# A change to a kernel

A Trainium2 kernel in raw Bass. Each change is traced through the code before it is run; then its result is given, and at the end why.

## The inputs

The reference program's inputs, by name, type and shape:

~~~text
L0_attn_x: float32 [16, 512, 128]
L0_attn_qkv_w: float32 [384, 128]
L0_attn_qkv_b: float32 [384]
L0_attn_proj_w: float32 [128, 128]
L0_attn_proj_b: float32 [128]
L0_ffn_router_w: float32 [160, 128]
L0_ffn_expert_bias: float32 [160]
L0_ffn_w_gate: float32 [160, 64, 128]
L0_ffn_w_down: float32 [160, 128, 64]
L0_ffn_w_gate_shared: float32 [64, 128]
L0_ffn_w_down_shared: float32 [128, 64]
L0_c: float32 [16, 128]
L0_wmod: float32 [128, 768]
~~~

## The kernel

This version passes the check below. Parts that the changes do not touch are left out, as marked.

~~~python
from contextlib import ExitStack
import concourse.bass as bass
import concourse.mybir as mybir
from concourse.alu_op_type import AluOpType as ALU
F32, BF16, I32, U32 = mybir.dt.float32, mybir.dt.bfloat16, mybir.dt.int32, mybir.dt.uint32
ACT = mybir.ActivationFunctionType
AX = mybir.AxisListType
P = 128
NB, S, D = 16, 512, 128
NT = S // P
H, HD = 16, 8
NE, TOPK, INTER = 160, 8, 64
NPAGE = NE + NB * S * TOPK // P
GRP = 4
NGRP = NPAGE // GRP
PCOL = -(-NPAGE // P)
SLOTS = 8
MAXROW = 48
Q_RUNS = ((0, (0, 0, 0)), (3, (1, 1)), (5, (2,)))
K_RUNS = ((0, (0, 1, 2)), (3, (0, 1)), (5, (0,)))
EPS = 1e-5
# ... lines 22 to 32 stand in the diff
    def done(self, ins, name):
        assert self.names[self.k % len(self.names)] == name, (name, self.names[self.k % len(self.names)])
        self.k += 1
        ins.then_inc(self.sem, 1)
    def wait(self, eng, name, n):
        wait(eng, self.sem, n * len(self.names) + self.names.index(name) + 1)
def wait(eng, sem, value):
    if not isinstance(value, int) or value > 0:
        eng.wait_ge(sem, value)
    if not isinstance(value, int) and eng.engine == mybir.EngineType.SP:
        apart(eng)
def apart(eng):
    eng.nop(nofuse=True)
def merge(*streams):
    timed = []
    for order, (steps, start, end, *lag) in enumerate(streams):
        share = (end - start) / len(steps)
        for k, step in enumerate(steps):
            for j, (name, f) in enumerate(step.items()):
                at = start + share * (k + 0.5 + j * (lag[0] if lag else 0.9) / max(len(step) - 1, 1))
                timed.append((at, order, k, j, {name: f}))
    return [t[-1] for t in sorted(timed, key=lambda t: t[:4])]
def run(eng_name, eng, steps):
    for step in steps:
        if eng_name in step:
            step[eng_name](eng)
def build(nc, x, wts, bvec, brow, wexp, wds, const, constb, out):
    with ExitStack() as ctx:
        def sb(name, shape, dt=F32):
            return ctx.enter_context(nc.sbuf_tensor(name, shape, dt))
        def sem(name):
# ... lines 64 to 71 stand in the diff
        w_all = sb("w_all", [P, nw])
        col = {}
        at = 0
# ... lines 75 to 82 left out
        wds_sb = sb("wds_sb", [INTER, D])
        c_all = sb("c_all", [P, const.shape[1]])
        cosT, sinT = c_all[:, 0:S], c_all[:, S:2 * S]
# ... lines 86 to 93 stand in the diff
        masked = sb("masked", [P, 2, S], BF16)
        ones_row = sb("ones_row", [1, P])
# ... lines 96 to 101 left out
        mod = sb("mod", [P, 6, NB])
# ... lines 103 to 107 left out
        vh = sb("vh", [P, NB, S])
        qm = sb("qm", [P, 2, 2, S], BF16)
        km = sb("km", [P, 2, 2, S], BF16)
        qe = sb("qe", [P, 2, 2, S], BF16)
        ke = sb("ke", [P, 2, 2, S], BF16)
# ... lines 113 to 116 left out
        var = sb("var", [P, NT])
        rstd = sb("rstd", [P, NT])
        xn = sb("xn", [P, NT, D])
        hT = sb("hT", [P, S])
        rot_a = sb("rot_a", [P, S])
        rot_b = sb("rot_b", [P, S])
        full = sb("full", [P, S])
        rest = sb("rest", [P, S])
# ... lines 125 to 129 left out
        oT = sb("oT", [P, 2, S])
# ... lines 131 to 133 left out
        onT, att = on_att[:, 0, :], on_att[:, 1, :]
        stat2 = sb("stat2", [P, NT, 6])
        mv2 = sb("mv2", [P, NT, 2])
        var2 = sb("var2", [P, NT])
# ... lines 138 to 155 stand in the diff
            .rearrange("p (k e) -> p k e", k=TOPK)
        page_bc = sb("page_bc", [P, 2, NE])
# ... lines 158 to 168 left out
        bank = [ctx.enter_context(nc.psum_tensor(f"bank{i}", [P, 512], F32)) for i in range(8)]
        MX, ST, PV, MA, MB = bank[0:2], bank[2:5], bank[5], bank[6], bank[7]
        s_const, s_x, s_zero, s_set, s_zfill, s_rest = (
            sem(n) for n in ("s_const", "s_x", "s_zero", "s_set", "s_zfill", "s_rest"))
        s_modd, s_modp, s_moda = sem("s_modd"), sem("s_modp"), sem("s_moda")
        pre_d = Events(sem("pre_d"), ["stats", "aggr", "var", "xn", "q_a", "q_b", "q", "k_a", "k_b", "k", "v"])
        pre_g = Events(sem("pre_g"), ["rstd", "q_rest", "q_3", "k_rest", "k_3"])
        pre_a = Events(sem("pre_a"), ["hT", "q_1", "q_2", "k_1", "k_2"])
        pre_p = Events(sem("pre_p"), ["T", "q_a", "q_b", "k_a", "k_b", "v"])
        s_store = {"q": sem("s_store_q"), "k": sem("s_store_k")}
        s_mxp, s_mxd = sem("s_mxp"), sem("s_mxd")
        fin_d = Events(sem("fin_d"), ["m1", "rest", "m2", "m3"])
        s_finp, s_fina, s_mstore = sem("s_finp"), sem("s_fina"), sem("s_mstore")
        s_ldm = [sem(f"s_ldm{c}") for c in range(4)]
        s_lde = [sem(f"s_lde{c}") for c in range(4)]
        s_exp, s_exa = sem("s_exp"), sem("s_exa")
# ... lines 185 to 201 stand in the diff
                            src[:, :].rearrange("p (o t) -> p o t", o=1).broadcast_to([P, 2, S])).then_inc(s_rest, 16)
        setup = [
            {"sp": lambda e: [
                e.dma_start(xr[:, 0:NT, :], x[0].rearrange("(t p) d -> p t d", p=P)).then_inc(s_x, 16),
                e.dma_start(w_all[:, :], wts).then_inc(s_const, 16),
                e.dma_start(c_all[:, :], const).then_inc(s_const, 16),
# ... lines 208 to 215 left out
            {"pool": lambda e: [
# ... lines 217 to 219 left out
             "dve": lambda e: [
                e.memset(zerob[:, :], 0.0).then_inc(s_set, 1),
                e.memset(oneb[:, :], 1.0).then_inc(s_set, 1),
                e.memset(mhalf[:, :], -0.5).then_inc(s_set, 1),
                e.memset(ones_row[:, :], 1.0).then_inc(s_set, 1),
                e.memset(zero_row[:, :], 0.0).then_inc(s_set, 1),
                e.memset(fill[:, :], 0.0).then_inc(s_set, 1),
# ... lines 227 to 237 stand in the diff
                               e.tensor_scalar(sig_c[:, :], sig_c[:, :], 1.0, None, ALU.add).then_inc(s_modd, 1),
# ... lines 239 to 241 left out
                               e.tensor_tensor(silu_c[:, :], sig_c[:, :], col["cT"], ALU.mult).then_inc(s_modd, 1)]},
# ... lines 243 to 261 left out
        def xtile(n, t):
            return xr[:, bass.ds(n * NT + t, 1), :].rearrange("p o d -> p (o d)")
        def seq(n):
            return xr[:, bass.ds(n * NT, NT), :]
# ... lines 266 to 271 left out
        ZG = 4
        Z0 = (NE // GRP + S * TOPK // P // GRP) // ZG
# ... lines 274 to 280 stand in the diff
        def clears(n):
            return [{"sp": lambda e, z=z: clear(e, n * ZN + (Z0 - ZN + z))} for z in range(ZN)]
# ... lines 283 to 298 left out
                pre_d.done(e.tensor_scalar(var[:, :], mv[:, :, 1], EPS, None, ALU.add), "var")
# ... lines 300 to 525 left out
        def pair(*units):
            def pe(e):
                for begin, product, _, _ in units:
                    begin(e)
                    product(e, 0)
                for k in range(1, 4):
                    for _, product, n, _ in units:
                        if k < n:
                            product(e, k)
            return pe
# ... lines 536 to 557 left out
                def take(e):
                    e.wait_ge(s_pv, 4 * n + c + 1)
                    wait(e, s_ot, 4 * n + c - 1)
                    e.activation(oT[:, c % 2, :], PV[:, :], ACT.Identity).then_inc(s_ov, 1)
# ... lines 562 to 582 left out
        def core(ne, nm):
# ... lines 584 to 599 left out
            while todo_m or todo_e:
# ... lines 601 to 608 left out
                step = {"pe": pair(*units_m, *units_e)}
# ... lines 610 to 618 left out
                    steps.extend(exp_loads(nm, (0,)))
# ... lines 620 to 626 stand in the diff
            e.indirect_dma_start(
                out=pages, in_=h2[:, t, :], in_offset=None,
                out_offset=bass.IndirectOffsetOnAxis(ap=pos_s[:, t * TOPK + k:t * TOPK + k + 1], axis=0),
            ).then_inc(s_scat, 16)
        def post(n):
            steps = []
            P_, A_, D_, G_ = post_p, post_a, post_d, post_g
# ... lines 634 to 647 left out
            def gate(e):
                P_.wait(e, "proj", n)
                A_.done(e.activation(att, MB[:, :], ACT.Identity, bias=ga_bp[:, bass.ds(n, 1)],
                                     scale=mcol(2, n)), "att")
# ... lines 652 to 659 left out
                D_.done(e.tensor_tensor(seq(n), seq(n), MB[:, :].rearrange("p (t d) -> p t d", d=D), ALU.add), "x1")
# ... lines 661 to 672 left out
                D_.done(e.tensor_scalar(var2[:, :], mv2[:, :, 1], EPS, None, ALU.add), "var")
# ... lines 674 to 712 left out
            def top(e):
                A_.wait(e, "log1", n)
                apart(e)
# ... lines 716 to 728 stand in the diff
            def choose(e):
                D_.wait(e, "cut", n)
                P_.wait(e, "z1", n - 1)
                D_.done(e.tensor_scalar(chosen[:, :, :], logit_cut[:, :, :], NEG, None, ALU.is_equal), "chosen")
            def count(e):
                D_.wait(e, "chosen", n)
# ... lines 735 to 741 stand in the diff
                A_.done(e.activation(sg[:, :, :], v8[:, :, :], ACT.Exp, scale=-1.0), "sig")
            def weigh(e):
                A_.wait(e, "sig", n)
# ... lines 745 to 833 left out
            def back(e):
                D_.wait(e, "zs1", n)
                for t in range(NT):
                    last = e.transpose(MB[:, t * P:(t + 1) * P], h2T[:, t * P:(t + 1) * P], ident)
                P_.done(last, "h2")
# ... lines 839 to 858 stand in the diff
            return [{"pool": lambda e, t=t, k=k: scatter(e, n, t, k)} for t in range(NT) for k in range(TOPK)]
        def turn_a(i, ex_=True, pre_=True, mx_=True, post_=True, scat_=True):
# ... lines 861 to 880 left out
                streams.append((scatters(i - 2), 0.0, 0.8))
# ... lines 882 to 907 stand in the diff
                e.wait_ge(s_ends, 16 * NB),
                wait(e, s_pv, 4 * NB),
# ... lines 910 to 916 stand in the diff
                                 page_no[:, c:c + 1], 0.0, ALU.is_le, ALU.add,
                                 accum_out=small[:, 1, c:c + 1]) for c in range(PCOL)][-1].then_inc(s_tabd, 1),
                e.wait_ge(s_tabd, 1),
                e.scalar_tensor_tensor(out=small[:, 2, :], in0=small[:, 1, :], scalar=-float(NE), in1=small[:, 0, :],
                                       op0=ALU.mult, op1=ALU.add).then_inc(s_tabd, 1),
                e.tensor_scalar(small[:, 3, :], page_no, float(NE), None, ALU.is_lt).then_inc(s_tabd, 1),
                e.wait_ge(s_tabd, 3),
# ... lines 924 to 927 left out
                e.tensor_tensor(small[:, 0, :], small[:, 0, :], small[:, 2, :], ALU.add).then_inc(s_tabd, 1),
                e.wait_ge(s_tabd, 6),
                e.tensor_scalar(table_i[:, :], small[:, 0, :], float(P), float((NE - 1) * P), ALU.mult, ALU.min)
                 .then_inc(s_tabd, 1)]},
            {"sp": lambda e: [
                e.wait_ge(s_tabd, 7),
                e.dma_start(table_d.rearrange("(c p) -> p c", p=P), table_i[:, :],
# ... lines 935 to 1022 stand in the diff
                        last = e.matmul(GT[g % 2][half:half + 64, (j // 2) * P:(j // 2 + 1) * P],
                                        w_in[:, g, j, 0:INTER], x_T[g % 2][:, j * P:(j + 1) * P],
                                        start=True, stop=True)
                    last.then_inc(s_G, 1)
                def silu(e, G=G - 1, g=(g - 1) % 4):
                    e.wait_ge(s_G, G + 1)
                    wait(e, s_Y, G - 1)
                    e.activation(h_g[g % 2], GT[g % 2][:, 0:2 * P], ACT.Silu).then_inc(s_H, 1)
                def down(e, G=G - 2, g=(g - 2) % 4):
                    e.wait_ge(s_H, G + 1)
                    wait(e, s_YD, G - 1)
                    wait(e, s_YA, G - 1)
                    for j in range(GRP):
                        half = 64 * (j % 2)
                        last = e.matmul(YP[g % 2][j % 2][:, (j // 2) * D:(j // 2 + 1) * D],
                                        h_g[g % 2][half:half + 64, (j // 2) * P:(j // 2 + 1) * P],
                                        w_in[half:half + 64, g, j, INTER:WROW], start=True, stop=True)
# ... lines 1040 to 1054 stand in the diff
                if not (first and g < 2):
                    pe.append(down)
                    dve.append(lambda e, f=y_out: f(e, 0, s_YD))
                    act.append(lambda e, f=y_out: f(e, 1, s_YA))
                if not (first and g < 1) and not (end and g > 0):
                    pe.append(gate)
# ... lines 1061 to 1169 stand in the diff
                run(name, e, turn_a(-2, ex_=False, mx_=False, post_=False, scat_=False))
                run(name, e, turn_a(-1, ex_=False, post_=False, scat_=False))
                run(name, e, turn_a(0, post_=False, scat_=False))
                run(name, e, turn_a(1, scat_=False))
                with e.Fori(2, NB - 2) as i:
                    run(name, e, turn_a(i))
                run(name, e, turn_a(NB - 2, pre_=False))
                run(name, e, turn_a(NB - 1, pre_=False, mx_=False))
# ... lines 1178 to 1204 stand in the diff
        block.gpsimd(program("pool"))
        block.tensor(program("pe"))
        block.vector(program("dve"))
        block.scalar(program("act"))
def kernel(L0_attn_x, L0_attn_qkv_w, L0_attn_qkv_b, L0_attn_proj_w, L0_attn_proj_b, L0_ffn_router_w,
# ... lines 1210 to 1217 left out
    h2, par, d = np.arange(8), np.arange(2), np.arange(HD)
# ... lines 1219 to 1222 left out
    wts = np.concatenate([
# ... lines 1224 to 1227 left out
    wexp = np.concatenate([wg, np.concatenate([wd, wd], axis=1)], axis=2).reshape(NE * P, WROW)
    freqs = (1.0 / 10000.0 ** (np.arange(HD // 2, dtype=np.float32) / np.float32(HD // 2))).astype(np.float32)
    angle = np.arange(S, dtype=np.float32)[:, None] * freqs[None, :]
    dd = order % HD
# ... lines 1232 to 1241 stand in the diff
    constb = np.concatenate([np.eye(P), (r < c) + TAKEN * (r == c), np.ones((P, P)), pick_lo, np.roll(pick_lo, P // 2, axis=1), np.tile(late, (2, 1)),
                             np.zeros((P, S - P)),
# ... lines 1244 to 1253 left out
~~~

## The check

Each version is built for the chip and then run in the instruction-level simulator with its race detector on. The run must end, and the outputs must be finite and agree with the reference within bounds. A version can fail by a data race, a semaphore race, a deadlock, NaN or inf, wrong values, a read of memory that it has not written, or a refusal by the build. The simulator fills memory that was never written with NaN and refuses most reads of bytes that still belong to an earlier tile.

## Change 1, to the kernel above

~~~diff
--- before.py
+++ after.py
@@ -22,11 +22,11 @@
 SCALE = 1.0 / HD ** 0.5
 NEG = -3.0e38
 WROW = INTER + D
-BASE, IDS, WTS = D, D + 1, D + 1 + TOPK
-ROW = WTS + TOPK
 TAKEN = float(2 ** 18)
-TAKERS = NB * S * TOPK
-FREE = 4 * GRP * P
+TILES = 8
+BPT = 7
+BODIES = 4
+LONE = NGRP // 4 - BPT * BODIES
 class Events:
     def __init__(self, sem, names):
         self.sem, self.names, self.k = sem, names, 0
@@ -64,8 +64,8 @@
             return ctx.enter_context(nc.semaphore(name))
         qd = nc.dram_tensor("q_stacks", (NB, 2, 64, 8 * S), BF16, kind="Internal").ap()
         kd = nc.dram_tensor("k_stacks", (NB, 2, 64, 8 * S), BF16, kind="Internal").ap()
-        pages = nc.dram_tensor("pages", (NPAGE * P, ROW), F32, kind="Internal").ap()
-        results = nc.dram_tensor("results", (TAKERS + FREE, D), F32, kind="Internal").ap()
+        pages = nc.dram_tensor("pages", (NPAGE * P, D), F32, kind="Internal").ap()
+        results = nc.dram_tensor("results", (NPAGE * P, D), F32, kind="Internal").ap()
         ends_d = nc.dram_tensor("page_ends", (1, NB * NE), F32, kind="Internal").ap()
         table_d = nc.dram_tensor("page_table", (PCOL * P,), I32, kind="Internal").ap()
         nw = wts.shape[1]
@@ -86,8 +86,6 @@
         ident = c_all[:, 2 * S:2 * S + P]
         iota_e = c_all[:, 2 * S + P:2 * S + P + NE]
         page_no = c_all[:, 2 * S + P + NE:2 * S + P + NE + PCOL]
-        o_ = 2 * S + P + NE + PCOL
-        row_0, row_free = c_all[:, o_:o_ + NT], c_all[:, o_ + NT:o_ + NT + GRP]
         cb_all = sb("cb_all", [P, 10 * P], BF16)
         identb, upper, onesb, pick_lo, pick_hi, late = (cb_all[:, i * P:(i + 1) * P] for i in range(6))
         mask_w = cb_all[:, 6 * P:10 * P]
@@ -138,18 +136,18 @@
         rstd2 = sb("rstd2", [P, NT])
         xn2 = sb("xn2", [P, NT, D])
         h2T = sb("h2T", [P, S])
-        h2 = sb("h2", [P, NT, ROW])
+        h2 = sb("h2", [P, NT, D])
         logit = sb("logit", [P, NT, NE])
-        free_rows = sb("free_rows", [P, GRP, ROW])
+        free_rows = sb("free_rows", [P, GRP, D])
         logit_cut = on_att[:, :, :].rearrange("p a t -> p (a t)")[:, 0:NT * NE].rearrange("p (t k) -> p t k", k=NE)
         chosen = sb("chosen", [P, NT, NE], BF16)
         v8 = sb("v8", [P, NT, TOPK])
-        i8 = sb("i8", [P, NT, TOPK], U32)
         pos8 = sb("pos8", [P, NT, TOPK])
-        row_of = sb("row_of", [P, NT])
         sg = sb("sg", [P, NT, TOPK])
         sg_sum = sb("sg_sum", [P, NT])
         pos_s = sb("pos_s", [P, NT * TOPK], U32)
+        pos_all = sb("pos_all", [P, NB, NT * TOPK], U32)
+        wts_all = sb("wts_all", [P, NB, NT * TOPK])
         step_p = sb("step_p", [P, 2, NE])
         place = xn2[:, :, :].rearrange("p t d -> p (t d)")[:, 0:2 * NE].rearrange("p (t k) -> p t k", k=NE)
         junk = on_att[:, :, :].rearrange("p a t -> p (a t)").bitcast(BF16)[:, 0:TOPK * NE] \
@@ -185,17 +183,16 @@
         s_pv, s_ov, s_ot, s_rd, s_on, s_vx = (sem(n) for n in ("s_pv", "s_ov", "s_ot", "s_rd", "s_on", "s_vx"))
         post_p = Events(sem("post_p"), ["onT", "proj", "attT", "h2T", "log0", "log1", "cnt", "bc", "z0", "z1", "h2"])
         post_a = Events(sem("post_a"), ["onT", "att", "h2T", "h2T_keep", "log0", "log1", "sig", "bc", "h2"])
-        post_d = Events(sem("post_d"), ["x1", "stats", "aggr", "var", "xn", "v8", "i8", "cut", "chosen",
+        post_d = Events(sem("post_d"), ["x1", "stats", "aggr", "var", "xn", "v8", "cut", "chosen",
                                         "w1", "w2", "w3", "w4", "w5", "total", "total_i", "full_i", "newp", "endp",
                                         "curd0", "jump0", "jump", "openrow", "filled", "fill", "curd1", "curd2", "cur", "nextp",
                                         "step0", "zs0", "place0", "pos0", "step1", "zs1", "place1", "pos1",
-                                        "pos_s", "base", "ids", "wts", "row_of"])
+                                        "pos_s", "pos_all", "wts"])
         post_g = Events(sem("post_g"), ["rstd"])
         s_scat = sem("s_scat")
         s_ends = sem("s_ends")
         s_tab, s_tabd, s_tabp = sem("s_tab"), sem("s_tabd"), sem("s_tabp")
-        s_out = sem("s_out")
-        SETDONE = 13
+        SETDONE = 9
         def plain_rows(e, n):
             for d, src in ((qd, zerob), (kd, oneb)):
                 e.dma_start(d[bass.ds(n, 1), :, MAXROW:64].rearrange("o a r (g t) -> (r g) (o a) t", t=S),
@@ -227,11 +224,7 @@
                 e.memset(nextp[:, :], float(NE)).then_inc(s_set, 1),
                 e.wait_ge(s_const, 96),
                 e.tensor_copy(cur[:, :], iota_e[0:1, :]).then_inc(s_set, 1),
-                e.tensor_copy(row_of[:, :], row_0).then_inc(s_set, 1),
-                e.memset(free_rows[:, :, 0:BASE], 0.0).then_inc(s_set, 1),
-                e.memset(free_rows[:, :, IDS:WTS], -1.0).then_inc(s_set, 1),
-                e.memset(free_rows[:, :, WTS:ROW], 0.0).then_inc(s_set, 1),
-                e.tensor_copy(free_rows[:, :, BASE], row_free).then_inc(s_set, 1)]},
+                e.memset(free_rows[:, :, :], 0.0).then_inc(s_set, 1)]},
             {"act": lambda e: [e.wait_ge(s_const, 96),
                                e.activation(sig_c[:, :], col["cT"], ACT.Exp, scale=-1.0).then_inc(s_moda, 1)]},
             {"dve": lambda e: [e.wait_ge(s_moda, 1),
@@ -274,7 +267,7 @@
         ZN = S * TOPK // P // GRP // ZG
         def clear(e, z):
             dst = pages[bass.ds(z * (ZG * GRP * P), ZG * GRP * P), :].rearrange("(b p r) c -> p b (r c)", b=ZG, p=P)
-            src = free_rows[:, :, :].rearrange("p (o r) c -> p o (r c)", o=1).broadcast_to([P, ZG, GRP * ROW])
+            src = free_rows[:, :, :].rearrange("p (o r) c -> p o (r c)", o=1).broadcast_to([P, ZG, GRP * D])
             e.dma_start(dst, src).then_inc(s_zfill, 16)
         def first_clears():
             return [{"sp": lambda e, z=z: [e.wait_ge(s_set, SETDONE), clear(e, z)]} for z in range(Z0)]
@@ -620,7 +613,7 @@
             return steps + todo + (exp_loads(nm, (1,)) if nm is not None else [])
         def scatter(e, n, t, k):
             if t == 0 and k == 0:
-                post_d.wait(e, "wts", n)
+                post_d.wait(e, "pos_s", n)
                 post_a.wait(e, "h2", n)
                 wait(e, s_zfill, 16 * (Z0 + ZN * n))
                 apart(e)
@@ -716,13 +709,9 @@
                 for t in range(NT):
                     last = e.max(v8[:, t, :], logit[:, t, :])
                 D_.done(last, "v8")
-            def top_at(e):
+            def cut(e):
                 D_.wait(e, "v8", n)
                 apart(e)
-                for t in range(NT):
-                    last = e.max_index(i8[:, t, :], v8[:, t, :], logit[:, t, :])
-                D_.done(last, "i8")
-            def cut(e):
                 for t in range(NT):
                     last = e.match_replace(logit_cut[:, t, :], v8[:, t, :], logit[:, t, :], NEG)
                 D_.done(last, "cut")
@@ -735,7 +724,7 @@
                 for t in range(NT):
                     last = e.matmul(MB[0:1, 0:NE], onesb[:, 0:1], chosen[:, t, :], start=(t == 0), stop=(t == NT - 1))
                 P_.done(last, "cnt")
-            steps += [{"dve": top}, {"dve": top_at}, {"dve": cut}, {"dve": choose, "pe": count}]
+            steps += [{"dve": top}, {"dve": cut}, {"dve": choose, "pe": count}]
             def sig(e):
                 D_.wait(e, "v8", n)
                 D_.wait(e, "wts", n - 1)
@@ -839,20 +828,18 @@
             def back_keep(e):
                 P_.wait(e, "h2", n)
                 wait(e, s_scat, 16 * NT * TOPK * n)
-                A_.done(e.activation(h2[:, :, 0:D], MB[:, :].rearrange("p (t d) -> p t d", d=D), ACT.Identity), "h2")
+                A_.done(e.activation(h2[:, :, :], MB[:, :].rearrange("p (t d) -> p t d", d=D), ACT.Identity), "h2")
             steps.append({"pe": back, "act": back_keep})
             def keep(e):
                 D_.wait(e, "pos1", n)
                 wait(e, s_scat, 16 * NT * TOPK * n)
                 D_.done(e.tensor_scalar(pos_s[:, :], pos8[:, :, :].rearrange("p t k -> p (t k)"), -TAKEN, None, ALU.add), "pos_s")
-                D_.done(e.tensor_copy(h2[:, :, BASE], row_of[:, :]), "base")
-                D_.done(e.tensor_scalar(h2[:, :, IDS:WTS], i8[:, :, :], float(P), None, ALU.mult), "ids")
+                D_.done(e.tensor_scalar(pos_all[:, bass.ds(n, 1), :].rearrange("p o k -> p (o k)"),
+                                        pos8[:, :, :].rearrange("p t k -> p (t k)"), -TAKEN, None, ALU.add), "pos_all")
                 D_.done(e.scalar_tensor_tensor(
-                    out=h2[:, :, WTS:ROW], in0=sg[:, :, :], scalar=2.5,
+                    out=wts_all[:, bass.ds(n, 1), :].rearrange("p o (t k) -> p (o t) k", k=TOPK), in0=sg[:, :, :], scalar=2.5,
                     in1=sg_sum[:, :].rearrange("p (t o) -> p t o", o=1).broadcast_to([P, NT, TOPK]),
                     op0=ALU.mult, op1=ALU.mult), "wts")
-                D_.wait(e, "base", n)
-                D_.done(e.tensor_scalar(row_of[:, :], row_of[:, :], float(S * TOPK), None, ALU.add), "row_of")
             steps.append({"dve": keep})
             return steps
         def scatters(n):
@@ -882,26 +869,24 @@
             return merge(*streams)
         small = sb("small", [P, 4, PCOL])
         tab = qm[0:1, :, :, :].rearrange("p a h t -> p (a h t)").bitcast(I32)[:, 0:PCOL * P]
-        page_expert = km[:, :, :, :].rearrange("p a h t -> p (a h t)").bitcast(F32)[:, 0:NPAGE]
         table_i = sb("table_i", [P, PCOL], I32)
         arena = prob[:, :, :].rearrange("p a b -> p (a b)")
         ends_bc = arena[:, 0:NB * NE]
         ends_junk = arena[:, NB * NE:4 * NB * NE].bitcast(BF16).rearrange("p (c e) -> p c e", c=PCOL)
         w_in = arena[:, 0:4 * GRP * WROW].rearrange("p (g j w) -> p g j w", g=4, j=GRP)
-        o_ = 2 * NB * NE
+        o_ = 4 * GRP * WROW
+        x_in = arena[:, o_:o_ + 4 * GRP * D].rearrange("p (g j c) -> p g j c", g=4, j=GRP)
+        o_ += 4 * GRP * D
         x_T = [arena[:, o_ + i * 512:o_ + (i + 1) * 512] for i in range(2)]
         h_g = [arena[:, o_ + 1024 + i * 256:o_ + 1024 + (i + 1) * 256] for i in range(2)]
-        x_in = arena[:, o_ + 1536:o_ + 1536 + 4 * GRP * ROW].rearrange("p (g j c) -> p g j c", g=4, j=GRP)
+        gb_bc = arena[:, 8192:8192 + NB * D].rearrange("p (n d) -> p n d", d=D)
         y_sb = v_ext[:, :, :, :].rearrange("p t h d -> p (t h d)").rearrange("p (g j d) -> p g j d", g=4, j=GRP)
-        hit, hit_k, hit_w = (sb(n, [P, GRP, TOPK]) for n in ("hit", "hit_k", "hit_w"))
-        rank_of = sb("rank_of", [P, GRP])
-        free_set = sb("free_set", [P, GRP])
-        w_of = sb("w_of", [P, 4, GRP])
-        res_row = sb("res_row", [P, 4, GRP], U32)
+        y8 = vh[:, :, :].rearrange("p n t -> p (n t)").rearrange("p (i k d) -> p i k d", i=TILES, k=TOPK)
+        o_sb = oT[:, :, :].rearrange("p a t -> p (a t)").rearrange("p (i d) -> p i d", d=D)
+        s_wl = [sem(f"s_wl{g}") for g in range(4)]
         s_xl = [sem(f"s_xl{g}") for g in range(4)]
         s_ys = [sem(f"s_ys{g}") for g in range(4)]
         s_T, s_XT, s_G, s_H, s_Y, s_YD, s_YA = (sem(n) for n in ("s_T", "s_XT", "s_G", "s_H", "s_Y", "s_YD", "s_YA"))
-        own_d = Events(sem("own_d"), ["hit", "hit_k", "hit_w", "rank", "set", "w", "place", "row"])
         LAST = NB - 1
         table = [
             {"sp": lambda e: [
@@ -910,7 +895,7 @@
                 e.dma_start(ends_bc, ends_d[0, :].partition_broadcast(P)).then_inc(s_tab, 16)]},
             {"dve": lambda e: [
                 e.wait_ge(s_tab, 16),
-                post_d.wait(e, "row_of", LAST),
+                post_d.wait(e, "wts", LAST),
                 [e.tensor_scalar(ends_junk[:, c, :], ends_bc, page_no[:, c:c + 1], 0.0, ALU.is_le, ALU.add,
                                  accum_out=small[:, 0, c:c + 1]) for c in range(PCOL)],
                 [e.tensor_scalar(junk[:, c, 0:NB], ends_bc.rearrange("p (n k) -> p n k", k=NE)[:, :, NE - 1],
@@ -935,88 +920,123 @@
                             allow_slow_non_contiguous=True).then_inc(s_tab, 16),
                 e.wait_ge(s_tab, 32),
                 e.dma_start(tab[:, :], table_d.rearrange("(o c) -> o c", o=1)).then_inc(s_tab, 16),
-                e.dma_start(page_expert.bitcast(I32), table_d[0:NPAGE].partition_broadcast(P)).then_inc(s_tab, 16),
-                e.wait_ge(s_tab, 64),
-                e.wait_ge(s_scat, 16 * NT * TOPK * NB)]},
-            {"dve": lambda e: [
-                e.wait_ge(s_tab, 64),
-                e.tensor_copy(page_expert, page_expert.bitcast(I32)).then_inc(s_tabd, 1)]},
+                e.wait_ge(s_tab, 48)]},
         ]
+        s_gbd, s_gbp, s_gba = (sem(n) for n in ("s_gbd", "s_gbp", "s_gba"))
+        s_shu, s_sha, s_shd, s_shg, s_shx = (sem(n) for n in ("s_shu", "s_sha", "s_shd", "s_shg", "s_shx"))
+        ones_sq = xn[:, 0, :]
+        diag4 = xn2[:, :, :]
+        def gate_step(q):
+            def dg(e):
+                if q == 0:
+                    pre_p.wait(e, "v", LAST)
+                    e.memset(ones_sq, 1.0).then_inc(s_gbd, 1)
+                else:
+                    e.wait_ge(s_gbp, q)
+                for a in range(4):
+                    last = e.tensor_scalar(diag4[:, a, :], ident, mod[:, 5, 4 * q + a:4 * q + a + 1], None, ALU.mult)
+                last.then_inc(s_gbd, 1)
+            def mm(e):
+                if q == 0:
+                    post_a.wait(e, "h2", LAST)
+                else:
+                    e.wait_ge(s_gba, q)
+                e.wait_ge(s_gbd, q + 2)
+                e.matmul(MB[:, :], ones_sq, diag4.rearrange("p a d -> p (a d)"),
+                         start=True, stop=True).then_inc(s_gbp, 1)
+            def take(e):
+                if q == 0:
+                    e.wait_ge(s_tabd, 1)
+                e.wait_ge(s_gbp, q + 1)
+                e.activation(gb_bc[:, 4 * q:4 * q + 4, :].rearrange("p a d -> p (a d)"), MB[:, :],
+                             ACT.Identity).then_inc(s_gba, 1)
+            return {"dve": dg, "pe": mm, "act": take}
+        gates = [gate_step(q) for q in range(4)]
+        hs = [rot_a, rot_b]
+        sh_tmp = [full, rest]
+        def shared():
+            steps = []
+            for n in range(NB):
+                b = n % 2
+                def up(e, n=n, b=b):
+                    if n == 0:
+                        e.wait_ge(s_fina, NB)
+                    wait(e, s_sha, n - 1)
+                    e.matmul(bank[2 * b][0:INTER, :], col["wgs"], vh[:, n, :], start=True, stop=True).then_inc(s_shu, 1)
+                def act(e, n=n, b=b):
+                    e.wait_ge(s_shu, n + 1)
+                    wait(e, s_shd, n - 1)
+                    e.activation(hs[b][0:INTER, :], bank[2 * b][0:INTER, :], ACT.Silu).then_inc(s_sha, 1)
+                def down(e, n=n, b=b):
+                    e.wait_ge(s_sha, n + 1)
+                    wait(e, s_shg, n - 1)
+                    for t in range(NT):
+                        last = e.matmul(bank[2 * b + 1][:, t * D:(t + 1) * D], hs[b][0:INTER, t * P:(t + 1) * P],
+                                        wds_sb[:, :], start=True, stop=True)
+                    last.then_inc(s_shd, 1)
+                def add(e, n=n, b=b):
+                    if n == 0:
+                        e.wait_ge(s_gba, 4)
+                    e.wait_ge(s_shd, n + 1)
+                    wait(e, s_shx, n - 1)
+                    e.tensor_tensor(sh_tmp[b].rearrange("p (t d) -> p t d", d=D),
+                                    bank[2 * b + 1][:, :].rearrange("p (t d) -> p t d", d=D),
+                                    gb_bc[:, n:n + 1, :].broadcast_to([P, NT, D]), ALU.mult).then_inc(s_shg, 1)
+                    e.wait_ge(s_shg, n + 1)
+                    e.tensor_tensor(seq(n), seq(n), sh_tmp[b].rearrange("p (t d) -> p t d", d=D), ALU.add) \
+                     .then_inc(s_shx, 1)
+                steps.append({"pe": up, "act": act})
+                steps.append({"pe": down, "dve": add})
+            return [steps[0]] + [st for n in range(1, NB) for st in (steps[2 * n], steps[2 * n - 1])] + [steps[-1]]
         TX, GT, YP = bank[0:2], bank[2:4], [bank[4:6], bank[6:8]]
-        def b_group(k, g):
-            return 4 * k + g
-        def b_rows(G):
-            return pages[bass.ds(G * GRP * P, GRP * P), :].rearrange("(j p) d -> p j d", p=P)
-        def b_load(k):
-            def f(e):
-                _, wrow = nc.values_load_multi_w_load_instructions(
-                    tab[0:1, bass.ds(k * 4 * GRP, 4 * GRP)], engines=[mybir.EngineType.SP],
-                    min_val=0, max_val=(NE - 1) * P,
-                    skip_runtime_bounds_check_because="every entry is a count, at least 0, and cut at the last expert")
+        def b_rows(d, G):
+            return d[bass.ds(G * GRP * P, GRP * P), :].rearrange("(j p) d -> p j d", p=P)
+        def b_load(e, k):
+            _, wrow = nc.values_load_multi_w_load_instructions(
+                tab[0:1, bass.ds(k * 4 * GRP, 4 * GRP)], engines=[mybir.EngineType.SP],
+                min_val=0, max_val=(NE - 1) * P,
+                skip_runtime_bounds_check_because="every entry is a count, at least 0, and cut at the last expert")
+            def weights(g):
+                for j in range(GRP):
+                    e.dma_start(w_in[:, g, j, :], wexp[bass.ds(wrow[g * GRP + j], P), :]).then_inc(s_wl[g], 16)
+            def rows_in(g):
+                e.dma_start(x_in[:, g, :, :], b_rows(pages, 4 * k + g)).then_inc(s_xl[g], 16)
+            if isinstance(k, int) and k == 0:
                 for g in range(4):
-                    G = b_group(k, g)
-                    wait(e, s_Y, G - 3)
-                    own_d.wait(e, "row", G - 4)
-                    e.dma_start(x_in[:, g, :, :], b_rows(G)).then_inc(s_xl[g], 16)
-                    for j in range(GRP):
-                        e.dma_start(w_in[:, g, j, :], wexp[bass.ds(wrow[g * GRP + j], P), :]).then_inc(s_xl[g], 16)
-            return {"sp": f}
-        def b_scatter(k):
-            def f(e):
+                    weights(g)
+                e.wait_ge(s_scat, 16 * NT * TOPK * NB)
                 for g in range(4):
-                    G = b_group(k, g)
-                    wait(e, s_YD, G + 1)
-                    wait(e, s_YA, G + 1)
-                    apart(e)
-                    for j in range(GRP):
-                        e.indirect_dma_start(
-                            out=results, in_=y_sb[:, g, j, :], in_offset=None,
-                            out_offset=bass.IndirectOffsetOnAxis(ap=res_row[:, g, j:j + 1], axis=0),
-                        ).then_inc(s_ys[g], 16)
-            return {"pool": f}
-        XL = 16 * (GRP + 1)
+                    rows_in(g)
+            else:
+                for g in range(4):
+                    e.wait_ge(s_Y, 4 * k + g - 3)
+                    weights(g)
+                    rows_in(g)
+                    y_store(e, k - 1, g)
+        def y_store(e, k, g):
+            G = 4 * k + g
+            e.wait_ge(s_YD, G + 1)
+            e.wait_ge(s_YA, G + 1)
+            apart(e)
+            e.dma_start(b_rows(results, G), y_sb[:, g, :, :]).then_inc(s_ys[g], 16)
         def b_steps(k, which):
             steps = []
             for g in which:
-                G = b_group(k, g)
+                G = 4 * k + g
                 first = isinstance(k, int) and k == 0
                 def tr(e, G=G, g=g):
-                    e.wait_ge(s_xl[g], XL * (k + 1))
+                    e.wait_ge(s_xl[g], 16 * (k + 1))
                     wait(e, s_XT, G - 1)
                     for j in range(GRP):
-                        last = e.transpose(TX[g % 2][:, j * P:(j + 1) * P], x_in[:, g, j, 0:D], ident)
+                        last = e.transpose(TX[g % 2][:, j * P:(j + 1) * P], x_in[:, g, j, :], ident)
                     last.then_inc(s_T, 1)
                 def xt(e, G=G, g=g):
                     e.wait_ge(s_T, G + 1)
                     wait(e, s_G, G - 1)
                     e.tensor_copy(x_T[g % 2], TX[g % 2][:, :]).then_inc(s_XT, 1)
-                def own(e, G=G, g=g, k=k):
-                    x_hit = page_expert[:, bass.ds(G * GRP, GRP)].rearrange("p (j o) -> p j o", o=1) \
-                        .broadcast_to([P, GRP, TOPK])
-                    own_d.wait(e, "row", G - 1)
-                    e.wait_ge(s_xl[g], XL * (k + 1))
-                    own_d.done(e.tensor_tensor(hit[:, :, :], x_in[:, g, :, IDS:WTS], x_hit, ALU.is_equal), "hit")
-                    own_d.wait(e, "hit", G)
-                    own_d.done(e.tensor_tensor(
-                        hit_k[:, :, :], hit[:, :, :],
-                        iota_e[:, 0:TOPK].rearrange("p (o k) -> p o k", o=1).broadcast_to([P, GRP, TOPK]), ALU.mult),
-                        "hit_k")
-                    own_d.done(e.tensor_tensor(hit_w[:, :, :], hit[:, :, :], x_in[:, g, :, WTS:ROW], ALU.mult), "hit_w")
-                    own_d.wait(e, "hit_k", G)
-                    own_d.done(e.tensor_reduce(rank_of[:, :], hit_k[:, :, :], AX.X, ALU.add), "rank")
-                    own_d.done(e.tensor_scalar(free_set[:, :], x_in[:, g, :, BASE], float(TAKERS), float(g * GRP * P),
-                                               ALU.is_ge, ALU.mult), "set")
-                    own_d.wait(e, "hit_w", G)
-                    wait(e, s_YD, G - 3)
-                    wait(e, s_YA, G - 3)
-                    own_d.done(e.tensor_reduce(w_of[:, g, :], hit_w[:, :, :], AX.X, ALU.add), "w")
-                    own_d.wait(e, "set", G)
-                    own_d.done(e.tensor_tensor(rank_of[:, :], rank_of[:, :], free_set[:, :], ALU.add), "place")
-                    own_d.wait(e, "place", G)
-                    wait(e, s_ys[g], 16 * GRP * k)
-                    own_d.done(e.tensor_tensor(res_row[:, g, :], rank_of[:, :], x_in[:, g, :, BASE], ALU.add), "row")
-                def gate(e, G=G - 1, g=(g - 1) % 4):
+                def gate(e, G=G - 1, g=(g - 1) % 4, loads=k + 1 if g >= 1 else k):
                     e.wait_ge(s_XT, G + 1)
+                    e.wait_ge(s_wl[g], 16 * GRP * loads)
                     wait(e, s_H, G - 1)
                     for j in range(GRP):
                         half = 64 * (j % 2)
@@ -1040,15 +1060,13 @@
                     last.then_inc(s_Y, 1)
                 def y_out(e, par, s_mine, G=G - 2, g=(g - 2) % 4, stores=k if g >= 2 else k - 1):
                     e.wait_ge(s_Y, G + 1)
-                    own_d.wait(e, "w", G)
-                    wait(e, s_ys[g], 16 * GRP * stores)
-                    for j in range(par, GRP, 2):
-                        dst, src = y_sb[:, g, j, :], YP[g % 2][par][:, (j // 2) * D:(j // 2 + 1) * D]
-                        if par == 0:
-                            last = e.tensor_scalar(dst, src, w_of[:, g, j:j + 1], None, ALU.mult)
-                        else:
-                            last = e.activation(dst, src, ACT.Identity, scale=w_of[:, g, j:j + 1])
-                    last.then_inc(s_mine, 1)
+                    wait(e, s_ys[g], 16 * stores)
+                    dst = y_sb[:, g, par::2, :]
+                    src = YP[g % 2][par][:, 0:2 * D].rearrange("p (j d) -> p j d", d=D)
+                    if par == 0:
+                        e.tensor_copy(dst, src).then_inc(s_mine, 1)
+                    else:
+                        e.activation(dst, src, ACT.Identity).then_inc(s_mine, 1)
                 step = {}
                 pe, dve, act = [], [], []
                 end = isinstance(k, int) and k == NGRP // 4
@@ -1061,109 +1079,93 @@
                     act.append(silu)
                 if not end:
                     pe.append(tr)
-                    dve += [xt, own]
+                    dve.append(xt)
                 for name, fs in (("pe", pe), ("dve", dve), ("act", act)):
                     step[name] = lambda e, fs=fs: [f(e) for f in fs]
                 steps.append(step)
             return steps
-        y8 = [arena[:, i * NT * TOPK * D:(i + 1) * NT * TOPK * D] for i in range(2)]
-        gb_bc = arena[:, 2 * NT * TOPK * D:2 * NT * TOPK * D + NB * D].rearrange("p (n d) -> p n d", d=D)
-        total_y = [b[:, :, :, :].rearrange("p a h t -> p (a h t)").bitcast(F32)[:, 0:NT * D] for b in (qe, ke)]
-        o_sb = [hT, full]
-        hs = att[0:INTER, :]
-        s_gbd, s_gbp, s_gba = (sem(n) for n in ("s_gbd", "s_gbp", "s_gba"))
-        s_sum, s_tot, s_gated, s_fin, s_shp, s_sha = (
-            sem(n) for n in ("s_sum", "s_tot", "s_gated", "s_fin", "s_shp", "s_sha"))
-        s_y8 = [sem("s_y8_0"), sem("s_y8_1")]
-        s_o = [sem("s_o0"), sem("s_o1")]
-        ones_sq = sb("ones_sq", [P, P])
-        diag4 = xn2[:, :, :]
-        def gates():
-            steps = [{"dve": lambda e: [e.memset(ones_sq[:, :], 1.0).then_inc(s_gbd, 1)]}]
-            for q in range(4):
-                def dg(e, q=q):
-                    if q:
-                        e.wait_ge(s_gbp, q)
-                    for a in range(4):
-                        last = e.tensor_scalar(diag4[:, a, :], ident, mod[:, 5, 4 * q + a:4 * q + a + 1], None, ALU.mult)
-                    last.then_inc(s_gbd, 1)
-                def mm(e, q=q):
-                    e.wait_ge(s_gbd, q + 2)
-                    e.wait_ge(s_YA, NGRP)
-                    if q:
-                        e.wait_ge(s_gba, q)
-                    e.matmul(bank[7][:, :], ones_sq[:, :], diag4.rearrange("p a d -> p (a d)"),
-                             start=True, stop=True).then_inc(s_gbp, 1)
-                def take(e, q=q):
-                    e.wait_ge(s_gbp, q + 1)
-                    e.activation(gb_bc[:, 4 * q:4 * q + 4, :].rearrange("p a d -> p (a d)"), bank[7][:, :],
-                                 ACT.Identity).then_inc(s_gba, 1)
-                steps.append({"dve": dg, "pe": mm, "act": take})
-            return steps
-        def shared(n, b):
-            def up(e):
-                wait(e, s_sha, n - 1)
-                e.matmul(bank[2 * b][0:INTER, :], col["wgs"], vh[:, bass.ds(n, 1), :].rearrange("p o t -> p (o t)"),
-                         start=True, stop=True).then_inc(s_shp, 1)
-            def act(e):
-                e.wait_ge(s_shp, 2 * n + 1)
-                e.activation(hs, bank[2 * b][0:INTER, :], ACT.Silu).then_inc(s_sha, 1)
-            def down(e):
-                e.wait_ge(s_sha, n + 1)
-                wait(e, s_tot, n - 1)
-                for t in range(NT):
-                    last = e.matmul(bank[2 * b + 1][:, t * D:(t + 1) * D], hs[:, t * P:(t + 1) * P], wds_sb[:, :],
-                                    start=True, stop=True)
-                last.then_inc(s_shp, 1)
-            return {"pe": lambda e: [up(e), down(e)], "act": act}
-        def y8_load(n, b, k):
-            def f(e):
-                wait(e, s_sum, n - 1)
-                e.dma_start(y8[b].rearrange("p (t r) -> p t r", t=NT),
-                            results[bass.ds(n * S * TOPK, S * TOPK), :].rearrange("(t p k) d -> p t (k d)", t=NT, p=P)) \
-                 .then_inc(s_y8[b], 16)
-            return {"sp": f}
-        def sums(n, b, k):
-            def total_(e):
-                e.wait_ge(s_y8[b], 16 * (k + 1))
-                wait(e, s_gated, n - 1)
-                e.tensor_reduce(total_y[b].rearrange("p (t d) -> p t d", d=D),
-                                y8[b].rearrange("p (t k d) -> p t d k", t=NT, k=TOPK), AX.X, ALU.add).then_inc(s_sum, 1)
-                e.wait_ge(s_sum, n + 1)
-                e.wait_ge(s_shp, 2 * n + 2)
-                e.tensor_tensor(total_y[b], total_y[b], bank[2 * b + 1][:, :], ALU.add).then_inc(s_tot, 1)
-            def gate(e):
-                wait(e, s_tot, n + 1)
-                wait(e, s_o[b], 16 * k)
-                e.tensor_tensor(o_sb[b].rearrange("p (t d) -> p t d", d=D), total_y[b].rearrange("p (t d) -> p t d", d=D),
-                                gb_bc[:, bass.ds(n, 1), :].broadcast_to([P, NT, D]), ALU.mult).then_inc(s_gated, 1)
-                wait(e, s_gated, n + 1)
-                e.tensor_tensor(o_sb[b].rearrange("p (t d) -> p t d", d=D), o_sb[b].rearrange("p (t d) -> p t d", d=D),
-                                seq(n), ALU.add).then_inc(s_fin, 1)
-            def put(e):
-                wait(e, s_fin, n + 1)
-                e.dma_start(out[bass.ds(n, 1)].rearrange("o (t p) d -> (o p) t d", p=P),
-                            o_sb[b].rearrange("p (t d) -> p t d", d=D)).then_inc(s_o[b], 16)
-            return {"dve": total_, "pool": gate}, {"sp": put}
-        def stage_c(e, name):
+        s_gt = [sem(f"s_gt{i}") for i in range(TILES)]
+        s_o = [sem(f"s_o{i}") for i in range(TILES)]
+        sum_d = Events(sem("sum_d"), ["mul", "sum", "gate", "fin"])
+        def gathers(e, n):
+            ready = NE // GRP // 4 + 2 * (n + 1)
+            for g in range(4):
+                e.wait_ge(s_ys[g], 16 * ready)
+            for t in range(NT):
+                i, T = (n * NT + t) % TILES, n * NT + t
+                sum_d.wait(e, "sum", T - TILES)
+                for k in range(TOPK):
+                    e.indirect_dma_start(
+                        out=y8[:, i, k, :], out_offset=None, in_=results[0:ready * 4 * GRP * P, :],
+                        in_offset=bass.IndirectOffsetOnAxis(ap=pos_all[:, n, t * TOPK + k:t * TOPK + k + 1], axis=0),
+                    ).then_inc(s_gt[i], 16)
+        def combine(e, m, i):
+            n, t, T = 2 * m + i // 4, i % 4, TILES * m + i
+            weights = wts_all[:, bass.ds(n, 1), t * TOPK:(t + 1) * TOPK].rearrange("p o (k c) -> p (o k) c", c=1)
+            e.wait_ge(s_gt[i], 16 * TOPK * (m + 1))
+            sum_d.done(e.tensor_tensor(y8[:, i, :, :], y8[:, i, :, :], weights.broadcast_to([P, TOPK, D]), ALU.mult), "mul")
+            sum_d.wait(e, "mul", T)
+            wait(e, s_o[i], 16 * m)
+            sum_d.done(e.tensor_reduce(o_sb[:, i, :], y8[:, i, :, :].rearrange("p k d -> p d k"), AX.X, ALU.add), "sum")
+            sum_d.wait(e, "sum", T)
+            sum_d.done(e.tensor_tensor(o_sb[:, i, :], o_sb[:, i, :],
+                                       gb_bc[:, bass.ds(n, 1), :].rearrange("p o d -> p (o d)"), ALU.mult), "gate")
+            sum_d.wait(e, "gate", T)
+            sum_d.done(e.tensor_tensor(o_sb[:, i, :], o_sb[:, i, :], xtile(n, t), ALU.add), "fin")
+        def put(e, m, i):
+            sum_d.wait(e, "fin", TILES * m + i)
+            e.dma_start(out[bass.ds(2 * m + i // 4, 1), (i % 4) * P:(i % 4 + 1) * P, :].rearrange("o p d -> p (o d)"),
+                        o_sb[:, i, :]).then_inc(s_o[i], 16)
+        def body(e, name, m):
+            ks = [LONE + BPT * m + q for q in range(BPT)]
+            if name == "sp":
+                for q, k in enumerate(ks):
+                    if not isinstance(m, int):
+                        if q == 0:
+                            put(e, m - 1, q)
+                        put(e, m - 1, q + 1)
+                    b_load(e, k)
+            if name in ("pe", "act", "dve"):
+                steps = [st for k in ks for st in b_steps(k, range(4))]
+                for at, step in enumerate(steps):
+                    run(name, e, [step])
+                    if name == "dve" and at % 7 in (3, 6):
+                        combine(e, m, 2 * (at // 7) + (at % 7 == 6))
+        def experts(e, name):
+            if name == "sp":
+                for k in range(2):
+                    b_load(e, k)
+                with e.Fori(2, LONE) as k:
+                    b_load(e, k)
+            if name in ("pe", "dve", "act"):
+                for k in range(2):
+                    run(name, e, b_steps(k, range(4)))
+                with e.Fori(2, LONE) as k:
+                    run(name, e, b_steps(k, range(4)))
+            if name == "pool":
+                e.wait_ge(s_shd, NB)
+                for n in range(NB):
+                    gathers(e, n)
+            else:
+                body(e, name, 0)
+                with e.Fori(1, BODIES) as m:
+                    body(e, name, m)
             if name == "sp":
                 for g in range(4):
-                    e.wait_ge(s_ys[g], 16 * GRP * NGRP // 4)
-                run(name, e, [y8_load(0, 0, 0), y8_load(1, 1, 0)])
-            if name == "pool":
-                e.wait_ge(s_gba, 4)
-            def pair(k, more=True):
-                for b in range(2):
-                    n = 2 * k + b
-                    sum_, put = sums(n, b, k)
-                    run(name, e, [shared(n, b), sum_] + ([y8_load(n + 2, b, k + 1)] if more else []) + [put])
-            pair(0)
-            with e.Fori(1, NB // 2 - 1) as k:
-                pair(k)
-            pair(NB // 2 - 1, more=False)
-            if name == "sp":
-                for b in range(2):
-                    e.wait_ge(s_o[b], 16 * NB // 2)
+                    y_store(e, NGRP // 4 - 1, g)
+                for i in range(TILES):
+                    put(e, BODIES - 1, i)
+                with e.Fori(BODIES, NB // 2) as m:
+                    for i in range(TILES):
+                        put(e, m, i)
+                for i in range(TILES):
+                    e.wait_ge(s_o[i], 16 * NB // 2)
+            if name in ("pe", "dve", "act"):
+                run(name, e, b_steps(NGRP // 4, range(2)))
+            if name == "dve":
+                with e.Fori(BODIES, NB // 2) as m:
+                    for i in range(TILES):
+                        combine(e, m, i)
         def program(name):
             def f(e):
                 run(name, e, setup)
@@ -1178,27 +1180,9 @@
                 run(name, e, merge((post(NB - 1), 0.0, 1.0), (scatters(NB - 2), 0.0, 0.8)))
                 run(name, e, scatters(NB - 1))
                 run(name, e, table)
-                if name == "sp":
-                    run(name, e, [b_load(0)])
-                    with e.Fori(1, NGRP // 4) as k:
-                        run(name, e, [b_load(k)])
-                if name == "pool":
-                    run(name, e, [b_scatter(0)])
-                    with e.Fori(1, NGRP // 4) as k:
-                        run(name, e, [b_scatter(k)])
-                if name in ("pe", "dve", "act"):
-                    if name == "pe":
-                        e.wait_ge(s_tabd, 7)
-                        post_d.wait(e, "zs1", LAST)
-                        pre_d.wait(e, "v", LAST)
-                    if name in ("dve", "act"):
-                        e.wait_ge(s_tabd, 8)
-                    run(name, e, b_steps(0, range(4)))
-                    with e.Fori(1, NGRP // 4) as k:
-                        run(name, e, b_steps(k, range(4)))
-                    run(name, e, b_steps(NGRP // 4, range(2)))
-                run(name, e, gates())
-                stage_c(e, name)
+                run(name, e, gates)
+                run(name, e, merge((shared(), 0.0, 1.0)))
+                experts(e, name)
             return f
         block = ctx.enter_context(nc.Block())
         block.sync(program("sp"))
@@ -1232,10 +1216,7 @@
     cos = np.cos(angle).astype(np.float32).T[dd % (HD // 2)]
     sin = np.sin(angle).astype(np.float32).T[dd % (HD // 2)] * np.where(dd < HD // 2, -1.0, 1.0)[:, None]
     page_no = np.arange(PCOL)[None, :] * P + np.arange(P)[:, None]
-    row_0 = (np.arange(NT)[None, :] * P + np.arange(P)[:, None]) * TOPK
-    row_free = TAKERS + np.arange(GRP * P).reshape(P, GRP)
-    const = np.concatenate([cos, sin, np.eye(P), np.tile(np.arange(NE), (P, 1)), page_no, row_0, row_free],
-                           axis=1).astype(np.float32)
+    const = np.concatenate([cos, sin, np.eye(P), np.tile(np.arange(NE), (P, 1)), page_no], axis=1).astype(np.float32)
     r, c = np.arange(P)[:, None], np.arange(P)[None, :]
     pick_lo = np.tile(np.eye(P // 2, P), (2, 1))
     late = np.where((P // 2 + np.arange(P // 2))[:, None] > np.arange(P)[None, :], -1e9, 0.0)
~~~

### Trace

1. The hunks in order.
- Constants: `ROW`, `TAKERS`, `FREE` go; `TILES`=8, `BPT`=7, `BODIES`=4, `LONE` come.
- `pages` and `results` become (NPAGE·P, D).
- `h2` and `free_rows` shrink; `i8` and `row_of` go; `pos_all` and `wts_all` are new.
- `post_d` names change; `SETDONE`=9; setup loses four `s_set` increments.
- `scatter` waits on "pos_s"; `top_at` goes; `keep` writes `pos_all`, `wts_all`.
- New aliases: `x_in`, `x_T`, `h_g`, `gb_bc` in `arena`, `y8` on `vh`, `o_sb` on `oT`; `s_wl` is new.
- `table` drops `page_expert` and the `s_scat` wait.
- `gates` (MB, `xn`, `xn2`) and `shared` (banks 0–3, `rot_a/b`, `full`, `rest`) move ahead of the experts.
- `b_load`, `y_store`, `gathers`, `combine`, `put`, `body`, `experts` are new or rewritten.
- `program` loses its waits before `b_steps`; the host `const` loses two blocks.

2. Counts. NPAGE = 160+512 = 672, NGRP = 168, NGRP//4 = 42, LONE = 14, PCOL = 6. Four `s_set` increments net are removed, 13−4 = 9, matching `SETDONE`. `cut` now carries `D_.wait(e, "v8", n)` for its read of `v8`. The names "pos_s", "pos_all", "wts" match the order in `keep`. `s_tab` now reaches 48 (three DMAs), as waited.

3. Arena layout in floats. `w_in` is 0..3072, `x_in` 3072..5120, `x_T` 5120..6144, `h_g` 6144..6656, `gb_bc` 8192..10240. `ends_bc` is 0..2560 and `ends_junk` 2560..10240, so `gb_bc` lies inside `ends_junk`. Do ACT's `take` writes race the DVE junk writes? `take` at q=0 has `e.wait_ge(s_tabd, 1)`, incremented by the last `tensor_scalar` of that DVE run, behind all `ends_junk` writes on a FIFO queue. SP's loads into `w_in` and `x_in` follow `e.wait_ge(s_tabd, 7)`. New SBUF is 2×2 KiB, less `ones_sq` and the shrunk tiles; the total cannot be formed.

4. Gates. `ones_sq` is `xn[:, 0, :]`, overwritten after `pre_p.wait(e, "v", LAST)`, which follows PE's "T" for the last batch. `s_gbd` runs 1 (memset), 2, 3, 4, 5; `mm` waits q+2. `diag4` is rewritten after `s_gbp` ≥ q, MB after `s_gba` ≥ q. The first `mm` waits for `post_a` "h2" of LAST, ACT's last printed read of MB in `post`. The PE step of `table` (`s_tabp`) is left out.

5. Shared. PE order is up0, up1, down0, up2, down1 and so on. up2 reuses bank 0 after `s_sha` ≥ 1. `act` for n=2 rewrites `rot_a` after `s_shd` ≥ 1, and down2 rewrites bank 1 after `s_shg` ≥ 1. `sh_tmp[b]` is reused after `s_shx` ≥ n−1. The read of `vh[:, n, :]` under the same meaning as before depends on the h2T_keep lines, which are left out.

6. Hand-over from `shared` to the experts on PE. The first `tr` writes bank 0, last read by act14; down15 waited for `s_sha` ≥ 16. `tr` for G=1 writes bank 1, last read by DVE's add14. down15 waited only for `s_shg` ≥ 14, which is add13, and add14 gives 15. Is bank 1 exposed? In the step g=1 the PE list is [gate(G=0), tr(G=1)]. gate(0) waits `s_XT` ≥ 1, incremented by xt(0), which follows all adds on DVE. That covers bank 1, and bank 3 for gate(1). Banks 4–7 are first written by down(0) after `s_H` ≥ 1.

7. `y8` over `vh`. POOL waits `e.wait_ge(s_shd, NB)`, PE's last `down`, which follows every `up` read. `y8` is 8×8×128 = 8192 = 16×512 floats. `o_sb` is 1024 = 8×128. The first write to `oT` by DVE follows `s_gt`, hence `s_shd`, hence PE's earlier work.

8. `x_in` reuse. The removed `own_d.wait(e, "row", G - 4)` leaves `e.wait_ge(s_Y, 4*k+g-3)`. For G=4 that is `s_Y` ≥ 1: down(0) done, later on PE than tr(0) and gate(0). `s_wl[g]` gains 64 a load; gate(G=3), issued at k=1, g=0, has loads = 1 and waits 64. Each semaphore is waited at full multiples, and the next load is gated by `s_Y`.

9. `y_sb` reuse and SP order. `b_load(k)` stores round k−1. y_out for G=6 (k=2, g=0, slot 2) has stores = 1, and waits for the store of G=2, issued in b_load(1) after `s_YD`, `s_YA` ≥ 3. SP at (k=1, g=0) needs y_out(0), in step (0,2), which needs only the k=0 loads. At (1,3) it needs y_out(3), in step (1,1), which needs tr(4) loaded at (1,0). No cycle appears.

10. Interleaving of gathers. `ready` = 10+2(n+1): 12 for n=0, 42 for n=15. Body m holds k = 14+7m..20+7m. Steps at = 3, 6, 10, 13, 17, 20, 24, 27 give i = 0..7. In body 3, combine i=0 (n=6) at k=35 needs ready = 24 rounds, and i=4 (n=7) needs 26; these stores were issued by b_load(26). In body 0, i=0 needs 12 rounds, issued in b_load(12); i=4 at k=18 needs 14. `combine(m, i)` waits for put(m−1, i): i=0 and 1 are put before b_load(q=0), i=2 before q=1, used at at=10. Those puts need "fin" of body m−1, which needs no later load. The tail runs m=4..7 with all 42 rounds from the final `y_store`. POOL's `sum_d.wait("sum", T-8)` frees `y8[:, i]`.

11. Do gathers read only written rows? The source is `results[0:ready*2048]`, which is 192 pages for n=0. After batch n at most 160+32(n+1) pages are in use if each new page opens only when one fills. The page allocation lines are left out; the clears use the same bound. SP stores later rows of `results` while gathers run, but these lie outside the declared slice. All 672 pages are cleared: Z0 = 12 plus ZN = 2 for each later batch reaches 42 blocks, so no NaN enters.

12. `s_ys[g]` waits by POOL. Stores on one slot are serialised: store r+1 needs y_out, which waited for 16·(r+1) in full. A wait at 16·ready therefore has one meaning. `s_gt[i]` and `s_o[i]` are serialised likewise.

13. Visibility of `pos_all`, `wts_all`, `seq`. POOL's reads follow `s_ys`, behind `s_YD`, incremented on DVE after `keep`. DVE's `table` waits "wts" of LAST. `combine` reads `xr` written by add15, whose `s_shx` = 16 is never waited on directly. Later DVE increments (`s_XT`) return through PE to DVE's wait on `s_Y`, which orders it provided the detector counts in-order completion. The same holds for `ones_sq`, covered by `s_gbd` ≥ 2. The scatter's wait on "pos_s" suffices, since `h2` is now written by ACT alone.

14. out = (Σ w·y)·gate + (x1 + shared·gate), equal to the old sum if the order of `sg` matches that of `pos8`. `pos_all` holds the same rows as `pos_s`, and `results` row r is computed from `pages` row r. The order of `sg` against `pos8` rests on left-out lines.

15. Build. SP's loop body holds seven `values_load_multi` calls of 16 values each, 112 in all; whether registers are freed between calls is not in the printed lines, and the Trainium skill does not say. Operands are legal: one PSUM input in `add`, no POOL access to PSUM.

16. Weighing. No printed line shows a certain fault. The open risks are SP register use in the loop and the unseen allocation bound. The riskiest new access is the early gather from `results`, closed by `e.wait_ge(s_ys[g], 16 * ready)` with the source cut to `ready` rounds. The forecast is a pass.

Verdict before the run: it passes the check (chance of passing: 62 in 100).

### Result

The version passed the check.

## Why change 1 passed

A near version deadlocked:

~~~text
DeadlockException: Deadlock detected!
simulate(): machine quiescent with 6 timeline(s) still parked — deadlock:
  Core 0: DVE waits for SP, SP waits for DVE.
  The program has branches, so an instruction said to be still to come may never run.
  Core 0: DVE is stuck at I-11883 (TensorReduce, kernel.py:1118): s_o5 (Sem187) is 0 and must be >= 16. SP I-3293 (DMACopy, kernel.py:1126) would add 16, but comes 5 instructions after I-3279, where SP is stuck; 2 more instructions would add to it.
[cut]
~~~

From that version to this one (the hunks that bear on the fault; 3 others are left out):

~~~diff
--- before.py
+++ after.py
@@ -1130,9 +1121,9 @@
             if name == "sp":
                 for q, k in enumerate(ks):
+                    if not isinstance(m, int):
+                        if q == 0:
+                            put(e, m - 1, q)
+                        put(e, m - 1, q + 1)
                     b_load(e, k)
-                    if not isinstance(m, int):
-                        put(e, m - 1, q)
-                        if q == BPT - 1:
-                            put(e, m - 1, q + 1)
             if name in ("pe", "act", "dve"):
                 steps = [st for k in ks for st in b_steps(k, range(4))]
~~~

The fragile place is the order of `put` and `b_load` on SP inside `body`. The rule comes from the code: SP and DVE each run in program order, so nothing ahead of `put(e, m - 1, i)` on SP may wait for DVE work placed after `combine(e, m, i)`.

`b_load` at q ends in `y_store(e, k - 1, g)` for g=3, which waits on `s_YD` from DVE step `at` = 4q+1. The combines follow steps 3, 6, 10, 13, 17, 20, 24, 27.

The near version put slot q after `b_load` q. Slots 0 to 4 need steps 1, 5, 9, 13, 17 and fit; slot 5 needs 21 but is awaited after 20. The message matches: DVE stands at the `tensor_reduce` behind `wait(e, s_o[i], 16 * m)` with s_o5 at 0 of 16, so m=1, and the DMA I-3293 lies behind SP's stall. The stall at I-3279 is likely `e.wait_ge(s_YD, G + 1)` with k=26, G=103, value 104; the excerpt does not name it. By count slot 6 (25 against 24) would also lock, not run.

This version issues `put(e, m - 1, q + 1)` before `b_load(e, k)`. Slot i ≥ 2 then needs only step 4i−7: 13 for slot 5, 17 for slot 6, 21 for slot 7. On the chip: not run.

The trace in hindsight. Step 10 decided it, but incompletely. It placed the puts of slots 0, 1 and 2 and closed on their wait for "fin". It never set the `s_YD` wait in the preceding `b_load` against slots 5 and 6, where the order matters most. Step 9 held the needed fact, but step 16 named the early gather as riskiest.

One sentence of step 6 is false: `down` for G=0 writes `YP[0]`, banks 4 and 5 only; banks 6 and 7 are first written by `down` for G=1, after `s_H` ≥ 2. Step 4 names a PE step of `table`, but no printed line shows one. Neither bears on the result.

Steps 4, 5, 11 and 14 rested on left-out lines; steps 13 and 15 on unknown detector and builder behaviour. The pass settles for this check: the 112 loaded values build, the page bound holds for these inputs, and the detector accepts the read of `xr` after add15.

To carry over. When stores for a previous loop trip are interleaved with loads on one issuing engine, tabulate for every slot the consumer step needed by the waits ahead of the store against the step at which the consumer waits for that store. The first slots can fit while a later one closes a cycle.
